# A change to a kernel

A Trainium2 kernel in raw Bass. Each change is traced through the code before it is run; then its result is given, and at the end why.

## The inputs

From the reference program:

~~~python
kernel_name = 'mk_xattn_seq_d1_seqx_r2_0a49e6'
~~~

The reference program's inputs, by name, type and shape:

~~~text
x: float32 [8, 1024, 512]
ctx_1024: float32 [8, 64, 512]
L0_xattn_wq: float32 [512, 512]
L0_xattn_wk: float32 [512, 512]
L0_xattn_wv: float32 [512, 512]
L0_xattn_bq: float32 [512]
L0_xattn_bk: float32 [512]
L0_xattn_bv: float32 [512]
L0_xattn_wo: float32 [512, 512]
L0_xattn_bo: float32 [512]
L0_xattn_ln1_g: float32 [512]
L0_xattn_ln1_b: float32 [512]
L0_xattn_ln2_g: float32 [512]
L0_xattn_ln2_b: float32 [512]
L0_xattn_w1: float32 [512, 2048]
L0_xattn_b1: float32 [2048]
L0_xattn_w2: float32 [2048, 512]
L0_xattn_b2: float32 [512]
~~~

## The kernel

This version passes the check below. Parts that the changes do not touch are left out, as marked.

~~~python
from contextlib import ExitStack
import numpy as np
import concourse.bass as bass
from concourse import mybir
F32 = mybir.dt.float32
F16 = mybir.dt.float16
BF16 = mybir.dt.bfloat16
I32 = mybir.dt.int32
ALU = mybir.AluOpType
ACT = mybir.ActivationFunctionType
AX_X = mybir.AxisListType.X
AX_XY = mybir.AxisListType.XY
P = 128
D = 512
KT = D // P
HEADS = 16
HD = D // HEADS
GH = P // HD
BATCH = 8
SQ = 1024
SC = 64
NCTX = BATCH * SC
FF = 2048
NJ = FF // P
CHUNK = 512
TT = CHUNK // P
HALF = CHUNK // 2
NCHUNK = BATCH * SQ // CHUNK
# ... lines 29 to 31 left out
TINY = 1e-18
# ... lines 33 to 37 left out
PLAN = {
# ... lines 39 to 44 left out
    23: [("V", 0), ("V", 1)], 24: [("V", 2), ("V", 3)],
    25: [("O", 0), ("O", 1), ("G", 0), ("O", 2), ("G", 1), ("D", 0), ("O", 3), ("G", 2), ("D", 1),
         ("G", 3), ("D", 2), ("D", 3)],
    27: [("N", 0), ("N", 1), ("N", 2), ("N", 3)],
# ... lines 49 to 71 stand in the diff
    eng.wait_ge(sem, value)
def cross_attention_block(nc, x, context, wq, wk, wv, bq, bk, bv, wo, bo,
# ... lines 74 to 77 left out
    with ExitStack() as ctx:
        def sb(name, shape, dt):
            return ctx.enter_context(nc.sbuf_tensor(name, shape, dt))
        def sem(name):
            return ctx.enter_context(nc.semaphore(name))
        wq_hi, wq_lo = (sb(n, [P, KT, D], F16) for n in ("wq_hi", "wq_lo"))
        wo_hi, wo_lo = (sb(n, [P, KT, D], F16) for n in ("wo_hi", "wo_lo"))
        PIECE = KT * D
        N1, N2 = FF // D, NJ // KT
# ... lines 87 to 91 left out
        w1_raw = [w2_all[:, :].bitcast(F32)[:, n * PIECE:(n + 1) * PIECE].rearrange("p (k n) -> p k n", k=KT)
                  for n in range(N1)]
        early = [w1_all[:, n * PIECE:(n + 1) * PIECE].rearrange("p (k n) -> p k n", k=KT) for n in range(6)]
        wk_hi, wk_lo, wv_hi, wv_lo, ctxT_hi, ctxT_lo = early
        early_f32 = w1_all[:, 6 * PIECE:].bitcast(F32)
        bv_row = early_f32[:, 0:D]
# ... lines 98 to 109 left out
        q_full = [carve(CHUNK) for _ in range(2)]
# ... lines 111 to 129 left out
        ctx_raw, wk_raw, wv_raw, wq_raw, wo_raw = (raw(raw_at, n) for n in range(5))
        unused = arena[:, gelu_at + PIECE:gelu_at + PIECE + PIECE // 2].bitcast(BF16)
# ... lines 132 to 136 left out
        aT_hi, aT_lo = act_T[:, 0], act_T[:, 1]
        qT_words = sb("qT", [P, 2 * KT * CHUNK], F16)
        qT = qT_words[:, :].rearrange("p (a k n) -> p a k n", a=2, k=KT)
        phl = qT_words[:, :].rearrange("p (t a n) -> p t a n", t=2, a=2)
        qT_hi, qT_lo = qT[:, 0], qT[:, 1]
# ... lines 142 to 148 stand in the diff
        v_sb = sb("v_sb", [P, 2, BATCH, D], F16)
        bo_row = sb("bo_row", [P, D], F32)
        b2_row = sb("b2_row", [P, D], F32)
# ... lines 152 to 154 left out
        W2_ORDER = (2, 3, 0, 1)
        NV = 6 * KT + NJ
        vec_rows = sb("vec_rows", [NV, P], F32)
        cols = sb("cols", [P, NV], F32)
        BQ, BK, G1, B1LN, G2, B2LN, B1F = (KT * n for n in range(7))
        bqp = sb("bqp", [P, KT], F32)
        bkp = sb("bkp", [P, KT], F32)
# ... lines 162 to 181 stand in the diff
        mv = sb("mv", [P, 2 * TT, 2], F32)
        ve = sb("ve", [P, 2 * TT], F32)
# ... lines 184 to 187 left out
        def col(n):
            return scales[:, n:n + 1]
        ff2_ps = ctx.enter_context(nc.psum_tensor("ff2_ps", [P, TT, D], F32))
# ... lines 191 to 200 stand in the diff
        vecs_loaded = sem("vecs_loaded")
        bv_loaded = sem("bv_loaded")
# ... lines 203 to 205 left out
        cols_ps = sem("cols_ps")
        cols_set = sem("cols_set")
# ... lines 208 to 218 stand in the diff
        conv_lo = sem("conv_lo")
        kv_ps = sem("kv_ps")
        wv_scaled = sem("wv_scaled")
        wv_out = sem("wv_out")
        kv_full_set, kv_hi, kv_out = (sem(n) for n in ("kv_full_set", "kv_hi", "kv_out"))
        v_biased = sem("v_biased")
        v_moved = sem("v_moved")
# ... lines 226 to 232 left out
        (t_ps, q_ps, s_ps, v_ps, o_ps, h_ps, ff1_done, ff2_done) = (sem(n) for n in (
            "t_ps", "q_ps", "s_ps", "v_ps", "o_ps", "h_ps", "ff1_done", "ff2_done"))
# ... lines 235 to 239 left out
        t_hi, t_lo, q_out, q_hi, q_lo, s_max, s_sub, e_set, s_sum, s_rec, p_norm = (sem(n) for n in (
            "t_hi", "t_lo", "q_out", "q_hi", "q_lo", "s_max", "s_sub", "e_set", "s_sum", "s_rec", "p_norm"))
# ... lines 242 to 249 left out
        CONV_K = convert_pieces(wk_raw, lambda k: col(AK), wk_hi, wk_lo)
        CONV_Q = convert_pieces(wq_raw, lambda k: gs1[:, k:k + 1], wq_hi, wq_lo)
# ... lines 252 to 259 left out
        CONV_FIRST = len(conversions)
        for piece, n in ((convert_w2, 0), (convert_w1, 1), (convert_w1, 2), (convert_w2, 1), (convert_w1, 3),
                         (convert_w2, 2), (convert_w2, 3)):
# ... lines 263 to 270 stand in the diff
                elif position < 7:
                    n = [2 * position - 5, 2 * position - 4]
                else:
                    n = [position + 2]
# ... lines 275 to 292 left out
        def _(sp):
            sp.dma_start(ctx_raw, ctx_rows).then_inc(ctx_loaded, 16)
            sp.dma_start(wk_raw, wk.rearrange("(k p) n -> p k n", p=P)).then_inc(w_loaded[W_K], 16)
            row = 0
            for v in (bq, bk, ln1_g, ln1_b, ln2_g, ln2_b, b1):
# ... lines 298 to 308 stand in the diff
                for q in range(GH):
                    for e in range(2):
                        at = (8 * s + 2 * q + e) * HD
                        sp.dma_start(wo_raw[q * HD:(q + 1) * HD, 2 * s + e], wo[at:at + HD, :]
                                     ).then_inc(w_loaded[W_O], 16)
# ... lines 314 to 321 left out
            def move_values(n, batches):
                even, odd = slice(batches.start, batches.stop, 2), slice(batches.start + 1, batches.stop, 2)
                sp.wait_ge(kv_out, KT + batches.stop // 2)
                for a in range(2):
                    for half in (slice(0, SC), slice(SC, P)):
                        sp.dma_start(v_sb[half, a, odd, :], v_sb[SC:P, a, even, :]).then_inc(v_moved, 16)
# ... lines 328 to 335 stand in the diff
                sp.dma_start_transpose(pT_blocks[t],
                                       prob_halves(c, t).rearrange("p a n -> p (a n)")).then_inc(z_moved[t], 16)
            def load_x(c, t):
                sp.wait_ge(x1_set, 4 * c + t + 1)
                sp.dma_start(x_sb[:, t], x_tiles[4 * c + (TT + t)]).then_inc(x_loaded[t], 16)
            def move_norm(c, n, into, moved):
                t = n % TT
                sp.wait_ge(n_lo, 8 * c + (n - 7))
                sp.sem_inc(moves_begun, 1)
                sp.dma_start_transpose(into[:, :, :, t * P:(t + 1) * P].rearrange("p a k n -> p (a k) n"),
                                       norm_hl[:, t].rearrange("p a n -> p (a n)")).then_inc(moved[t], 16)
            def slot(c, par, attn, ff, batch):
# ... lines 348 to 356 stand in the diff
                        sp.wait_ge(conv_lo, len(conversions))
                    for t in range(TT):
# ... lines 359 to 376 left out
        def _(pool):
# ... lines 378 to 383 left out
                                    base=0, pattern=[[0, HEADS // 2], [-1, SC]], channel_multiplier=1).then_inc(const_set, 1)
            def rstd_of(c, n):
# ... lines 386 to 400 stand in the diff
            def values_low(n):
# ... lines 402 to 410 stand in the diff
                    for a in range(2):
                        keys = kT_sb[:, a, :, bass.ds(batch * SC, SC)]
                        nc.gpsimd.tensor_tensor(
                            kblk[:, a], keys.unsqueeze(2).to_broadcast([P, KT, 2, SC]),
                            mask_k[:, :].unsqueeze(1).unsqueeze(3).to_broadcast([P, KT, 2, SC]),
                            ALU.mult).then_inc(blk_set, 1)
# ... lines 417 to 424 left out
                def normalise(t):
                    pool.wait_ge(s_rec, 4 * c + t + 1)
                    pr = probs[t].rearrange("p (h k) -> p h k", k=SC)
                    nc.gpsimd.tensor_tensor(pr, pr, rsum[:, t, :].unsqueeze(2).to_broadcast([P, HEADS, SC]),
                                            ALU.mult).then_inc(p_norm, 1)
                def add_b2():
                    pool.wait_ge(ln_out, 8 * c)
                    for t in range(TT):
                        nc.gpsimd.tensor_tensor(x1[1 - par][:, t], x1[1 - par][:, t], b2_row[:, :], ALU.add
                                                ).then_inc(x1b_set, 1)
                if not attn:
# ... lines 436 to 449 stand in the diff
                else:
                    if batch is not None:
                        pool.wait_ge(v_ps, 4 * c)
                        pool.wait_ge(q_ps, 4 * c + 1)
# ... lines 454 to 467 left out
        def _(act):
# ... lines 469 to 475 stand in the diff
                    if n == conv_w1[piece] - KT and piece >= N1 // 2:
                        act.wait_ge(conv_lo, conv_w2[piece - N1 // 2])
                nc.scalar.activation(hi, src, ACT.Copy, scale=scale).then_inc(conv_hi, 1)
# ... lines 479 to 508 stand in the diff
                    done, into, hi = (t_ps, t_hi, aT_hi) if kind == "T" else (h_ps, h_hi, hT[par][:, 0])
                    act.wait_ge(done, 4 * c + t + 1)
                    nc.scalar.activation(hi[:, :, t * P:(t + 1) * P], bank.rearrange("p (k n) -> p k n", k=KT),
                                         ACT.Copy).then_inc(into, 1)
                elif kind in "GA":
                    ahead, n = (0, TT + t) if kind == "G" else (1, t)
                    if ahead and isinstance(c, int) and c == NCHUNK - 1:
# ... lines 516 to 522 stand in the diff
                    act.wait_ge(q_ps, 4 * c + t + 1)
# ... lines 524 to 531 stand in the diff
                    nc.scalar.activation(probs[t], probs[t], ACT.Exp, scale=col(CE)).then_inc(e_set, 1)
                elif kind == "Z":
                    act.wait_ge(p_norm, 4 * c + t + 1)
                    if t < 2:
                        act.wait_ge(s_ps, 4 * c + TT)
                        wait(act, z_moved[t], 16 * c)
# ... lines 538 to 547 left out
            def values_full(n):
                act.wait_ge(kv_ps, KT + n + 1)
                act.wait_ge(kv_out, KT + n - 1)
                nc.scalar.activation(kv_full[n % 2], ff1_ps[:, n % 2, :], ACT.Copy, scale=col(CV)
                                     ).then_inc(kv_full_set, 1)
# ... lines 553 to 571 stand in the diff
                    if first and 2 * g == BIAS_COLUMNS_AT:
                        bias_rows(1, D, bias_rows_sb)
                    if ff and g < NJ:
# ... lines 575 to 577 left out
                        else:
                            wait(act, g_lo, NJ * c + (-NJ))
                        nc.scalar.activation(gelu_full[g % 2], ff1_ps[:, g % 2, :], ACT.Gelu,
                                             bias=b1p[:, g:g + 1], scale=col(C1)).then_inc(g_full, 1)
                    for position in (2 * g, 2 * g + 1):
# ... lines 583 to 598 stand in the diff
            links = [0]
            def link(ins):
                links[0] += 1
                ins.then_inc(chain, 1)
                dve.wait_ge(chain, links[0])
# ... lines 604 to 608 left out
            for h in range(GH):
                last = nc.vector.memset(mask_k[HD * h:HD * (h + 1), h % 2:h % 2 + 1], 1.0)
# ... lines 611 to 644 left out
            def maximum_rows(n):
                w = widths[n]
                dve.wait_ge(rows_ps[n], 1)
                link(nc.vector.reduce_max(row_max[0:w, n:n + 1], turned[n], AX_X))
                nc.vector.tensor_scalar(on_diagonal[0:w, n, 0:w], ident[0:w, 0:w], row_max[0:w, n:n + 1], None,
                                        ALU.mult).then_inc(diagonal_set[n], 1)
# ... lines 651 to 653 left out
            def absmax(n, src, axis=AX_X, done=None):
                nc.vector.tensor_reduce(maxima[:, n:n + 1], src, axis, ALU.max, apply_absolute_value=True
                                        ).then_inc(done or chain, 1)
                links[0] += done is None
            dve.wait_ge(ctx_loaded, 16)
            absmax(MC, ctx_raw, AX_XY)
            dve.wait_ge(w_loaded[W_K], 16)
            absmax(MK, wk_raw, AX_XY)
            dve.wait_ge(cols_ps, 1)
            nc.vector.tensor_copy(cols[:, :], at_ps[:, 0, 0:NV]).then_inc(cols_set, 1)
# ... lines 664 to 674 stand in the diff
                return power[:, first:(first if last is None else last) + 1]
            def r(first, last=None):
                return inverse[:, first:(first if last is None else last) + 1]
            def gm(first, last=None):
                return gmax[:, first:(first if last is None else last) + 1]
            def sc(first, last=None):
                return scales[:, first:(first if last is None else last) + 1]
            def times(out, *terms):
                src, *rest = terms
                if len(rest) == 1:
                    link(nc.vector.tensor_scalar(out, src, rest[0], None, ALU.mult))
                else:
                    link(nc.vector.tensor_scalar(out, src, rest[0], rest[1], ALU.mult, ALU.mult))
            def powers(first, last):
                link(nc.vector.tensor_scalar(a(first, last).bitcast(I32), bounds(first, last).bitcast(I32),
                                             0x7F800000, None, ALU.bitwise_and))
# ... lines 691 to 706 stand in the diff
                dve.wait_ge(ctx_hi, k + 1)
# ... lines 708 to 715 stand in the diff
            def first_stats(t):
# ... lines 717 to 725 stand in the diff
                times(sc(AQ), r(LQ), 2.0 ** 13)
                times(gs1[:, :], cols[:, G1:G1 + KT], col(AQ))
                times(sc(SQY), r(LBQ), 2.0 ** 14)
# ... lines 729 to 769 stand in the diff
                low(aT_lo[:, :, rows], at_ps[:, t % 2, :].rearrange("p (k n) -> p k n", k=KT), 1.0,
                    aT_hi[:, :, rows], t_lo)
                if t < 2:
                    norm_apply(c, t + 2, x_sb[:, t + 2])
            T_step(0, 0)
            T_step(0, 1)
            for n in range(CONV_K, CONV_Q):
# ... lines 777 to 791 stand in the diff
                        w2_scales()
                for n in conversions_at(c, position):
                    convert(n)
            def slot(c, par, attn, ff, batch):
                last = isinstance(c, int) and c == NCHUNK - 1
                def step(kind, t):
                    bank = at_ps[:, t % 2, :]
# ... lines 799 to 888 left out
        def _(pe):
            def triple(out_ap, pairs):
                last, n = None, 3 * len(pairs)
                i = 0
                for (s_hi, s_lo), (m_hi, m_lo) in pairs:
                    for s, m in ((s_hi, m_hi), (s_hi, m_lo), (s_lo, m_hi)):
                        last = nc.tensor.matmul(out_ap, s, m, start=(i == 0), stop=(i == n - 1))
                        i += 1
                return last
            pe.wait_ge(const_set, 1)
            pe.wait_ge(ctx_loaded, 16)
            for k in range(KT):
                for n in range(KT):
                    last = nc.tensor.transpose(ff2_ps[:, k, n * P:(n + 1) * P], ctx_raw[:, n, k * P:(k + 1) * P],
                                               ident[:, :])
            last.then_inc(ctxT_ps, 1)
            pe.wait_ge(vecs_loaded, 7 * 16)
            nc.tensor.transpose(at_ps[:, 0, 0:NV], vec_rows[:, :], ident[0:NV, 0:NV]).then_inc(cols_ps, 1)
# ... lines 907 to 914 stand in the diff
                nc.tensor.matmul(spread[n], ones[0:widths[n], :], on_diagonal[0:widths[n], n, 0:widths[n]],
                                 start=True, stop=True).then_inc(gmax_ps[n], 1)
            def bias_rows(n, ln_b, weight):
                quarter = P // KT
                for k in range(KT):
                    for m in range(KT):
                        w = weight(k, m)
                        last = nc.tensor.matmul(bias_bank[n][m * quarter:(m + 1) * quarter, 0:w.shape[-1]],
                                                cols[:, ln_b + k:ln_b + k + 1].to_broadcast([P, quarter]), w,
                                                start=(k == 0), stop=(k == KT - 1))
                last.then_inc(bias_rows_ps[n], 1)
            def bias_columns(n, width, rows):
                pe.wait_ge(bias_rows_set[n], 1)
                for b in range(width // P):
                    last = nc.tensor.transpose(bias_cols[n][:, b * P:(b + 1) * P], rows[:, b * P:(b + 1) * P],
                                               ident[:, :])
                last.then_inc(biases_ps[n], 1)
            pe.wait_ge(cols_set, 1)
            maximum_rows(0)
# ... lines 934 to 940 stand in the diff
                                               ident[:, :])
                last.then_inc(done, 1)
            def T_step(c, t):
                pe.wait_ge(ln_out, 8 * c + t + 1)
                if t < 2:
                    wait(pe, h_lo, 4 * c + (t - 1))
# ... lines 947 to 979 stand in the diff
                def step(kind, t):
                    bank = at_ps[:, t % 2, :]
                    rows = slice(t * P, (t + 1) * P)
                    if kind == "T":
# ... lines 984 to 993 stand in the diff
                            pe.wait_ge(q_out, 4 * c + (t - 1))
                        triple(bank, [((wq_hi[:, k, rows], wq_lo[:, k, rows]), (aT_hi[:, k], aT_lo[:, k]))
                                      for k in range(KT)]).then_inc(q_ps, 1)
                    elif kind == "S":
# ... lines 998 to 1005 left out
                        for g in range(KT):
                            for i, (s, a) in enumerate(((0, 0), (0, 1), (1, 0))):
                                for e in range(2):
                                    half = slice(SC * e, SC * (e + 1))
                                    last = nc.tensor.matmul(halves(c, t)[:, e, g * P:(g + 1) * P], qT[half, s, g, rows],
# ... lines 1011 to 1041 left out
                    elif kind == "H":
# ... lines 1043 to 1047 left out
                        transposes(xhat[:, t % 2, :], bank, h_ps)
                old = hT[1 - par]
                for g in range(GROUPS):
# ... lines 1051 to 1060 stand in the diff
                            pe.wait_ge(conv_lo, conv_w1[g // KT])
                        if g == 0 and isinstance(c, int) and c == 1:
# ... lines 1063 to 1070 left out
                        cut = slice(g % KT * P, (g % KT + 1) * P)
# ... lines 1072 to 1119 left out
~~~

## The check

Each version is built for the chip and then run in the instruction-level simulator with its race detector on. The run must end, and the outputs must be finite and agree with the reference within bounds. A version can fail by a data race, a semaphore race, a deadlock, NaN or inf, wrong values, a read of memory that it has not written, or a refusal by the build. The simulator fills memory that was never written with NaN and refuses most reads of bytes that still belong to an earlier tile.

## Change 1, to the kernel above

~~~diff
--- before.py
+++ after.py
@@ -49,23 +49,26 @@
     29: [("A", 0), ("A", 1), ("C", 0), ("A", 2)], 30: [("C", 1), ("A", 3), ("C", 2)], 31: [("C", 3)],
 }
 PLAN_FIRST = {
-    0: [("Q", 0)], 1: [("Q", 1)], 2: [("Q", 2)], 3: [("Q", 3)],
-    4: [("S", 0)], 5: [("W", 2)], 6: [("S", 1), ("E", 0), ("U", 0)], 7: [("W", 3)],
-    8: [("S", 2), ("E", 1), ("U", 1)], 9: [("S", 3), ("E", 2), ("U", 2)], 10: [("E", 3), ("U", 3)],
-    12: [("Z", 0), ("L", 0)], 13: [("Z", 1), ("L", 1)], 14: [("Z", 2), ("L", 2)], 15: [("Z", 3), ("L", 3)],
-    16: [("V", 0), ("V", 1)], 17: [("V", 2), ("V", 3)],
+    0: [("Q", 0), ("Q", 1)], 2: [("Q", 2)], 3: [("Q", 3)],
+    4: [("S", 0), ("S", 1)], 5: [("E", 0)], 6: [("U", 0), ("S", 2), ("E", 1)],
+    7: [("W", 0), ("X", 0), ("Y", 0), ("U", 1)], 8: [("S", 3), ("E", 2), ("Z", 0), ("L", 0)],
+    9: [("W", 1), ("U", 2), ("E", 3)], 10: [("X", 1), ("U", 3), ("Z", 1), ("L", 1)],
+    11: [("W", 2), ("X", 2)], 12: [("Z", 2), ("L", 2)], 13: [("W", 3), ("Z", 3), ("L", 3)],
+    14: [("Y", 1)], 15: [("Y", 2)], 16: [("X", 3), ("Y", 3)],
+    17: [("V", 0), ("V", 1)], 18: [("V", 2), ("V", 3)],
     19: [("O", 0)], 20: [("O", 1)], 21: [("O", 2)], 22: [("O", 3)],
     23: [("H", 0)], 24: [("H", 1)], 25: [("H", 2)], 26: [("H", 3)],
     27: [("N", 0), ("N", 1)], 28: [("N", 2), ("N", 3)],
     29: [("A", 0), ("A", 1), ("C", 0), ("A", 2)], 30: [("C", 1), ("A", 3), ("C", 2)], 31: [("C", 3)],
 }
-W1_SUMS_AT = (0, 1, 2)
-W2_SUMS_AT = (3, 4, 20, 21)
+W1_SUMS_AT = (0, 2, 4, 6)
+W2_SUMS_AT = (19, 20, 21, 22)
 BIAS_ROWS_AT, BIAS_COLUMNS_AT = 10, 12
-SCALES_AT = 14
-REDUCE_AT = {2: (12, 14), 3: (24, 26)}
-CONV_FROM = 15
-W2_SCALES_AT = 26
+FF_BIAS_AT, SCALES_AT = 13, 16
+REDUCE_AT = {2: (0, 0), 3: (14, 16), 4: (22, 24)}
+CONV_AT = {13: (0, 1, 2, 3), 17: (4, 5), 18: (6, 7)}
+VALUES_AT = 3
+W2_SCALES_AT = 25
 def wait(eng, sem, value):
     if isinstance(value, int) and value <= 0:
         return
@@ -142,7 +145,7 @@
         phl_spare = norm_hl[:, :, :, :].rearrange("p (u v) a n -> p u (v a n)", u=2).rearrange(
             "p u (a n) -> p u a n", a=2)
         def spare(c, t):
-            return t >= 2
+            return t >= 2 and isinstance(c, int) and c == 0
         def prob_halves(c, t):
             return phl_spare[:, t - 2] if spare(c, t) else phl[:, t % 2]
         kT_sb = sb("kT_sb", [P, 2, KT, NCTX], F16)
@@ -162,20 +165,20 @@
         b1p = sb("b1p", [P, NJ], F32)
         gs1 = sb("gs1", [P, KT], F32)
         gs2 = sb("gs2", [P, KT], F32)
-        MC, MK, MV, MBK, MBV, MQ, MG1, MBQ, MO, MG2, MB1, M1 = range(12)
+        MC, MK, MBK, MG1, MG2, MQ, MBQ, MV, MO, MBV, MB1, M1 = range(12)
         M2 = M1 + N1
-        ROUNDS = (slice(MC, MQ), slice(MQ, MO), slice(MO, M2), slice(M2, M2 + N2))
+        ROUNDS = (slice(MC, MQ), slice(MQ, MV), slice(MV, MB1), slice(MB1, M2), slice(M2, M2 + N2))
         maxima = sb("maxima", [P, M2 + N2], F32)
         gmax = sb("gmax", [P, M2 + N2], F32)
-        row_max = sb("row_max", [P, 4], F32)
-        on_diagonal = sb("on_diagonal", [P, 4, 8], F32)
+        row_max = sb("row_max", [P, 5], F32)
+        on_diagonal = sb("on_diagonal", [P, 5, 8], F32)
         ones = sb("ones", [P, P], F32)
-        LC, LK, LV, LBK, LBV, LQ, LBQ, L1, LO, LBG, L2 = range(11)
+        LC, LK, LBK, LQ, LBQ, LV, LO, LBV, L1, LBG, L2 = range(11)
         bound = sb("bound", [P, 11], F32)
         power = sb("power", [P, 11], F32)
         inverse = sb("inverse", [P, 11], F32)
         tmp = sb("tmp", [P, 2], F32)
-        AC, AK, AV, SK, SV, CK, CV, AQ, SQY, CQ, CE, A1, AO, SG, C1, CO, A2, C2 = range(18)
+        AC, AK, SK, CK, AQ, SQY, CQ, CE, AV, AO, SV, CV, CO, A1, SG, C1, A2, C2 = range(18)
         scales = sb("scales", [P, 18], F32)
         minus_half = sb("minus_half", [P, 1], F32)
         stats = sb("stats", [P, 2 * TT, 6], F32)
@@ -191,10 +194,11 @@
         ff1_ps = ctx.enter_context(nc.psum_tensor("ff1_ps", [P, 2, CHUNK], F32))
         at_ps = ctx.enter_context(nc.psum_tensor("at_ps", [P, 2, CHUNK], F32))
         widths = [r.stop - r.start for r in ROUNDS]
-        turned = [(at_ps[:, 0, :] if n < 2 else ff2_ps[:, 3, :])[0:w, P:2 * P] for n, w in enumerate(widths)]
-        spread = [(at_ps[:, 0, :] if n < 2 else ff2_ps[:, 3, :])[:, 2 * P:2 * P + w] for n, w in enumerate(widths)]
-        bias_bank = (at_ps[:, 1, :], ff1_ps[:, 0, :])
-        bias_cols = (at_ps[:, 0, :], ff1_ps[:, 1, :])
+        round_bank = (at_ps[:, 0, :], ff2_ps[:, 3, :], ff2_ps[:, 3, :], ff2_ps[:, 2, :], ff2_ps[:, 3, :])
+        turned = [bank[0:w, P:2 * P] for bank, w in zip(round_bank, widths)]
+        spread = [bank[:, 2 * P:2 * P + w] for bank, w in zip(round_bank, widths)]
+        bias_bank = (at_ps[:, 1, :], ff2_ps[:, 2, :])
+        bias_cols = (at_ps[:, 0, :], ff2_ps[:, 3, :])
         w_loaded = [sem(f"w_loaded{n}") for n in range(4 + N1 + N2)]
         W_K, W_V, W_Q, W_O, W_1, W_2 = 0, 1, 2, 3, 4, 4 + N1
         ctx_loaded = sem("ctx_loaded")
@@ -208,11 +212,12 @@
         ctxT_ps = sem("ctxT_ps")
         bias_rows_ps, bias_rows_set, biases_ps = ([sem(f"{n}{i}") for i in range(2)] for n in (
             "bias_rows_ps", "bias_rows_set", "biases_ps"))
-        max_ready, scales_ready, rows_ps, diagonal_set, gmax_ps = ([sem(f"{n}{i}") for i in range(4)] for n in (
+        max_ready, scales_ready, rows_ps, diagonal_set, gmax_ps = ([sem(f"{n}{i}") for i in range(5)] for n in (
             "max_ready", "scales_ready", "rows_ps", "diagonal_set", "gmax_ps"))
         sums_ready = sem("sums_ready")
         kv_scales_ready = sem("kv_scales_ready")
         chain = sem("chain")
+        table_set = sem("table_set")
         pool_chain = sem("pool_chain")
         ctx_hi, ctx_lo = sem("ctx_hi"), sem("ctx_lo")
         conv_hi = sem("conv_hi")
@@ -263,8 +268,7 @@
             piece(n)
         def conversions_at(c, position):
             if isinstance(c, int) and c == 0:
-                n = position - CONV_FROM
-                return [CONV_Q + n] if 0 <= n < CONV_FIRST - CONV_Q else []
+                return [CONV_Q + n for n in CONV_AT.get(position, ())]
             if isinstance(c, int) and c == 1:
                 if position < 4:
                     n = [position - 1] if position else []
@@ -298,11 +302,11 @@
                 n = v.shape[0] // P
                 sp.dma_start(vec_rows[row:row + n, :], v.rearrange("(k p) -> k p", p=P)).then_inc(vecs_loaded, 16)
                 row += n
-            sp.dma_start(wv_raw, wv.rearrange("(k p) n -> p k n", p=P)).then_inc(w_loaded[W_V], 16)
-            sp.dma_start(bv_row, bv.rearrange("(a n) -> a n", a=1).to_broadcast([P, D])).then_inc(bv_loaded, 16)
             sp.dma_start(wq_raw, wq.rearrange("(k p) n -> p k n", p=P)).then_inc(w_loaded[W_Q], 16)
             for t in range(TT):
                 sp.dma_start(x_sb[:, t], x_tiles[t]).then_inc(x_loaded[t], 16)
+            sp.dma_start(wv_raw, wv.rearrange("(k p) n -> p k n", p=P)).then_inc(w_loaded[W_V], 16)
+            sp.dma_start(bv_row, bv.rearrange("(a n) -> a n", a=1).to_broadcast([P, D])).then_inc(bv_loaded, 16)
             for v, dst in ((bo, bo_row[:, :]), (b2, b2_row[:, :])):
                 sp.dma_start(dst, v.rearrange("(a n) -> a n", a=1).to_broadcast([P, D])).then_inc(rows_loaded, 16)
             for s in range(2):
@@ -328,8 +332,6 @@
                 sp.wait_ge(v_moved, (6 * n + 4) * 16)
                 for a in range(2):
                     sp.dma_start(v_sb[SC:P, a, even, :], v_sb[0:SC, a, even, :]).then_inc(v_moved, 16)
-            move_values(0, slice(0, 2))
-            move_values(1, slice(2, BATCH))
             def move_probs(c, t):
                 sp.wait_ge(z_lo, 4 * c + t + 1)
                 sp.sem_inc(moves_begun, 1)
@@ -348,9 +350,12 @@
                 first = isinstance(c, int) and c == 0
                 loads = attn and not (isinstance(c, int) and c == NCHUNK - 1)
                 if attn:
+                    if first:
+                        move_values(0, slice(0, 2))
                     for t in range(TT):
                         move_probs(c, t)
-                    if isinstance(c, int) and c == 0:
+                    if first:
+                        move_values(1, slice(2, BATCH))
                         for n in W2_ORDER[2:]:
                             load_w2(n)
                     if isinstance(c, int) and c == 1:
@@ -386,15 +391,15 @@
                 pool.wait_ge(ln_ve, 8 * c + n + 1)
                 nc.gpsimd.tensor_tensor(rstd[:, n:n + 1], ve[:, n:n + 1], minus_half[:, :], ALU.pow
                                         ).then_inc(ln_rstd, 1)
-            for k in range(KT):
-                pool.wait_ge(wv_scaled, k + 1)
-                nc.gpsimd.tensor_tensor(wv_lo[:, k], wv_raw[:, k], wv_hi[:, k], ALU.subtract).then_inc(wv_out, 1)
+            for n in range(2):
+                rstd_of(0, n)
             pool.wait_ge(const_dve, 1)
             for m in range(KT):
                 pool.wait_ge(kv_hi, m + 1)
                 nc.gpsimd.tensor_tensor(kT_sb[:, 1, m], kv_full[m % 2], kT_sb[:, 0, m], ALU.subtract
                                         ).then_inc(kv_out, 1)
-                rstd_of(0, m)
+                if m < 2:
+                    rstd_of(0, 2 + m)
             def values_bias(n):
                 pool.wait_ge(kv_full_set, KT + n + 1)
                 nc.gpsimd.tensor_tensor(kv_full[n % 2], kv_full[n % 2], bv_row, ALU.add).then_inc(v_biased, 1)
@@ -402,9 +407,6 @@
                 pool.wait_ge(kv_hi, KT + n + 1)
                 nc.gpsimd.tensor_tensor(v_sb[:, 1, 2 * n], kv_full[n % 2], v_sb[:, 0, 2 * n], ALU.subtract
                                         ).then_inc(kv_out, 1)
-            for n in range(2):
-                values_bias(n)
-                values_low(n)
             def slot(c, par, attn, ff, batch):
                 first = isinstance(c, int) and c == 0
                 def key_blocks():
@@ -436,14 +438,21 @@
                     add_b2()
                     return
                 if first:
+                    pool.wait_ge(kv_out, KT)
                     key_blocks()
+                    for k in range(KT):
+                        pool.wait_ge(wv_scaled, k + 1)
+                        nc.gpsimd.tensor_tensor(wv_lo[:, k], wv_raw[:, k], wv_hi[:, k], ALU.subtract
+                                                ).then_inc(wv_out, 1)
+                    values_bias(0)
+                    values_low(0)
+                    for t in range(TT):
+                        normalise(t)
                     pool.wait_ge(v_moved, 6 * 16)
                     batch_values()
-                    for n in range(2, KT):
+                    for n in range(1, KT):
                         values_bias(n)
                         values_low(n)
-                    for t in range(TT):
-                        normalise(t)
                     pool.wait_ge(v_moved, 12 * 16)
                     pool.wait_ge(rows_loaded, 2 * 16)
                     add_bo()
@@ -469,7 +478,7 @@
             def convert(n):
                 src, scale, hi, lo = conversions[n]
                 if n == CONV_FIRST:
-                    act.wait_ge(scales_ready[3], 1)
+                    act.wait_ge(scales_ready[4], 1)
                 for piece in range(N2):
                     if n == conv_w2[piece] - KT:
                         act.wait_ge(conv_lo, conv_w1[piece])
@@ -479,30 +488,37 @@
             def magnitudes(n, sums_before):
                 act.wait_ge(w_loaded[n], HEADS * 16 if n == W_O else 16)
                 wait(act, sums_ready, sums_before)
-                src, column = ((wo_raw, MO) if n == W_O else (w1_raw[n - W_1], M1 + n - W_1) if n < W_2 else
+                src, column = ((wq_raw, MQ) if n == W_Q else (wv_raw, MV) if n == W_V else (wo_raw, MO) if n == W_O else (w1_raw[n - W_1], M1 + n - W_1) if n < W_2 else
                                (w2_raw[n - W_2], M2 + n - W_2))
                 nc.scalar.activation(unused, src.rearrange("p k n -> p (k n)"), ACT.Abs,
                                      accum_out=maxima[:, column:column + 1]).then_inc(sums_ready, 1)
             def bias_rows(n, width, into):
                 act.wait_ge(bias_rows_ps[n], 1)
                 nc.scalar.activation(into, bias_bank[n][:, 0:width], ACT.Copy).then_inc(bias_rows_set[n], 1)
+            act.wait_ge(chain, 3)
+            nc.scalar.activation(unused[:, 0:1], minus_half[:, :], ACT.Copy).then_inc(table_set, 1)
+            act.wait_ge(table_set, 1)
+            magnitudes(W_Q, 0)
             act.wait_ge(ctxT_ps, 1)
             act.wait_ge(scales_ready[0], 1)
             for k in range(KT):
                 nc.scalar.activation(ctxT_hi[:, k], ctxT_banks[k], ACT.Copy, scale=col(AC)).then_inc(ctx_hi, 1)
                 convert(k)
-            bias_rows(0, P, q_full[0][:, 0:P])
-            for k in range(KT):
-                nc.scalar.activation(wv_hi[:, k], wv_raw[:, k], ACT.Copy, scale=col(AV))
-                nc.scalar.activation(wv_raw[:, k], wv_raw[:, k], ACT.Copy, scale=col(AV)).then_inc(wv_scaled, 1)
+                if k == 1:
+                    bias_rows(0, P, q_full[0][:, 0:P])
             act.wait_ge(kv_scales_ready, 1)
-            for m in range(KT):
+            def keys_out(m):
                 act.wait_ge(kv_ps, m + 1)
                 if m >= 2:
                     act.wait_ge(kv_out, m - 1)
                 for into, done in ((kv_full[m % 2], kv_full_set), (kT_sb[:, 0, m], kv_hi)):
                     nc.scalar.activation(into, ff1_ps[:, m % 2, :], ACT.Identity,
                                          bias=bkp[:, m:m + 1], scale=col(CK)).then_inc(done, 1)
+            def values_scaled():
+                act.wait_ge(scales_ready[2], 1)
+                for k in range(KT):
+                    nc.scalar.activation(wv_hi[:, k], wv_raw[:, k], ACT.Copy, scale=col(AV))
+                    nc.scalar.activation(wv_raw[:, k], wv_raw[:, k], ACT.Copy, scale=col(AV)).then_inc(wv_scaled, 1)
             def step(c, par, kind, t):
                 bank = at_ps[:, t % 2, :]
                 if kind in "TH":
@@ -516,7 +532,7 @@
                         return
                     act.wait_ge(ln_out, 8 * c + (8 * ahead + n + 1))
                     wait(act, q_moved[t] if kind == "G" else h_moved[t], 16 * c)
-                    if kind == "G" or isinstance(c, int) and c == 0:
+                    if isinstance(c, int) and c == 0:
                         act.wait_ge(z_moved[2 + t // 2], 16 * c + 16)
                     nc.scalar.activation(norm_hl[:, t, 0], xhat[:, t % 2], ACT.Copy).then_inc(n_hi, 1)
                 elif kind == "Q":
@@ -524,8 +540,9 @@
                     wait(act, q_lo, 4 * c + (t - 1))
                     nc.scalar.activation(q_full[t % 2], bank, ACT.Identity, bias=bqp[:, t:t + 1],
                                          scale=col(CQ)).then_inc(q_out, 1)
-                elif kind == "W":
+                elif kind == "X":
                     values_full(t)
+                elif kind == "Y":
                     values_high(t)
                 elif kind == "E":
                     act.wait_ge(s_sub, 4 * c + t + 1)
@@ -553,19 +570,19 @@
             def values_high(n):
                 act.wait_ge(v_biased, n + 1)
                 nc.scalar.activation(v_sb[:, 0, 2 * n], kv_full[n % 2], ACT.Copy).then_inc(kv_hi, 1)
+            keys_out(0)
+            keys_out(1)
             step(0, 0, "T", 0)
             step(0, 0, "T", 1)
-            values_full(0)
+            keys_out(2)
             act.wait_ge(scales_ready[1], 1)
             for n in range(CONV_K, CONV_Q):
                 convert(n)
-            values_high(0)
             step(0, 0, "T", 2)
-            values_full(1)
             step(0, 0, "T", 3)
-            values_high(1)
-            magnitudes(W_O, 0)
-            magnitudes(W_1, 1)
+            keys_out(3)
+            magnitudes(W_V, 1)
+            magnitudes(W_O, 2)
             def slot(c, par, attn, ff, batch):
                 first = isinstance(c, int) and c == 0
                 for g in range(GROUPS):
@@ -583,16 +600,18 @@
                         if attn:
                             for kind, t in plan(c, position):
                                 step(c, par, kind, t)
-                        if first and position == CONV_FROM:
-                            act.wait_ge(scales_ready[2], 1)
+                        if first and position == SCALES_AT + 1:
+                            act.wait_ge(scales_ready[3], 1)
                         for n in conversions_at(c, position):
                             convert(n)
                         if first and position in W1_SUMS_AT:
-                            n = W1_SUMS_AT.index(position) + 1
-                            magnitudes(W_1 + n, n + 1)
+                            n = W1_SUMS_AT.index(position)
+                            magnitudes(W_1 + n, n + 3)
                         if first and position in W2_SUMS_AT:
                             n = W2_SUMS_AT.index(position)
-                            magnitudes(W_2 + W2_ORDER[n], N1 + n + 1)
+                            magnitudes(W_2 + W2_ORDER[n], N1 + n + 3)
+                        if first and position == VALUES_AT:
+                            values_scaled()
             slots(act, slot, loads=True)
         @block.vector
         def _(dve):
@@ -664,11 +683,7 @@
             dve.wait_ge(cols_set, 1)
             absmax(MG1, cols[:, G1:G1 + KT])
             absmax(MBK, cols[:, BK:BK + KT])
-            absmax(MG2, cols[:, G2:G2 + KT])
-            dve.wait_ge(w_loaded[W_V], 16)
-            absmax(MV, wv_raw, AX_XY)
-            dve.wait_ge(bv_loaded, 16)
-            absmax(MBV, bv_row, done=max_ready[0])
+            absmax(MG2, cols[:, G2:G2 + KT], done=max_ready[0])
             def bounds(first, last=None):
                 return bound[:, first:(first if last is None else last) + 1]
             def a(first, last=None):
@@ -691,16 +706,15 @@
                 link(nc.vector.reciprocal(r(first, last), a(first, last)))
             maximum_rows(0)
             maxima_everywhere(0)
-            link(nc.vector.tensor_scalar(bounds(LC, LV), gm(MC, MV), TINY, None, ALU.max))
-            times(tmp[:, :], bounds(LK, LV), bounds(LC), float(D))
-            link(nc.vector.tensor_tensor(bounds(LBK, LBV), tmp[:, :], gm(MBK, MBV), ALU.add))
-            powers(LC, LBV)
-            nc.vector.tensor_scalar(sc(AC, AV), r(LC, LV), 2.0 ** 13, None, ALU.mult).then_inc(scales_ready[0], 1)
+            link(nc.vector.tensor_scalar(bounds(LC, LK), gm(MC, MK), TINY, None, ALU.max))
+            times(tmp[:, 0:1], bounds(LK), bounds(LC), float(D))
+            link(nc.vector.tensor_tensor(bounds(LBK), tmp[:, 0:1], gm(MBK), ALU.add))
+            powers(LC, LBK)
+            nc.vector.tensor_scalar(sc(AC, AK), r(LC, LK), 2.0 ** 13, None, ALU.mult).then_inc(scales_ready[0], 1)
             dve.wait_ge(scales_ready[0], 1)
-            times(sc(SK, SV), r(LBK, LBV), 2.0 ** 14)
-            times(tmp[:, :], r(LBK, LBV), a(LC), 2.0 ** -12)
-            link(nc.vector.tensor_tensor(sc(CK, CV), tmp[:, :], a(LK, LV), ALU.mult))
-            times(bv_row, bv_row, col(SV))
+            times(sc(SK), r(LBK), 2.0 ** 14)
+            times(tmp[:, 0:1], r(LBK), a(LC), 2.0 ** -12)
+            link(nc.vector.tensor_tensor(sc(CK), tmp[:, 0:1], a(LK), ALU.mult))
             nc.vector.tensor_scalar(bkp[:, :], cols[:, BK:BK + KT], col(SK), None, ALU.mult
                                     ).then_inc(kv_scales_ready, 1)
             for k in range(KT):
@@ -708,8 +722,6 @@
                 low(ctxT_lo[:, k], ctxT_banks[k], col(AC), ctxT_hi[:, k], ctx_lo)
                 convert(k)
             def query_bias():
-                dve.wait_ge(w_loaded[W_Q], 16)
-                absmax(MQ, wq_raw, AX_XY)
                 dve.wait_ge(biases_ps[0], 1)
                 link(nc.vector.tensor_tensor(bqp[:, :], bias_cols[0][:, 0:P:P // KT], cols[:, BQ:BQ + KT], ALU.add))
                 absmax(MBQ, bqp[:, :], done=max_ready[1])
@@ -717,9 +729,8 @@
                 dve.wait_ge(x_loaded[t], 16)
                 norm_stats(0, t, x_sb[:, t])
             def query_scales():
-                maximum_rows(1)
                 maxima_everywhere(1)
-                link(nc.vector.tensor_scalar(gm(MQ, MG1), gm(MQ, MG1), TINY, None, ALU.max))
+                link(nc.vector.tensor_scalar(gm(MG1, MQ), gm(MG1, MQ), TINY, None, ALU.max))
                 times(bounds(LQ), gm(MQ), gm(MG1))
                 link(nc.vector.scalar_tensor_tensor(bounds(LBQ), bounds(LQ), LN_BOUND, gm(MBQ), ALU.mult, ALU.add))
                 powers(LQ, LBQ)
@@ -729,41 +740,53 @@
                 times(sc(CQ), r(LBQ), a(LQ), 2.0 ** -9)
                 times(sc(CE), a(LBQ), a(LBK), 2.0 ** -28 * float(HD) ** -0.5)
                 nc.vector.tensor_scalar(bqp[:, :], bqp[:, :], col(SQY), None, ALU.mult).then_inc(scales_ready[1], 1)
+            def value_scales():
+                link(nc.vector.tensor_scalar(bounds(LV, LO), gm(MV, MO), TINY, None, ALU.max))
+                times(tmp[:, 0:1], bounds(LV), bounds(LC), float(P))
+                link(nc.vector.tensor_tensor(bounds(LBV), tmp[:, 0:1], gm(MBV), ALU.add))
+                powers(LV, LBV)
+                times(sc(AV, AO), r(LV, LO), 2.0 ** 13)
+                times(sc(SV), r(LBV), 2.0 ** 14)
+                times(tmp[:, 0:1], r(LBV), a(LC), 2.0 ** -12)
+                link(nc.vector.tensor_tensor(sc(CV), tmp[:, 0:1], a(LV), ALU.mult))
+                times(sc(CO), a(LBV), a(LO), 2.0 ** -27)
+                nc.vector.tensor_scalar(bv_row, bv_row, col(SV), None, ALU.mult).then_inc(scales_ready[2], 1)
+                dve.wait_ge(scales_ready[2], 1)
+            for t in range(2):
+                first_stats(t)
             query_bias()
-            for t in range(TT):
+            maximum_rows(1)
+            for t in range(2, TT):
                 first_stats(t)
-            query_scales()
             for t in range(2):
                 norm_apply(0, t, x_sb[:, t])
+            query_scales()
             def feed_forward_bias():
                 dve.wait_ge(biases_ps[1], 1)
                 link(nc.vector.tensor_tensor(
                     b1p[:, :].rearrange("p (n b) -> p b n", b=KT),
                     bias_cols[1].rearrange("p (b n r) -> p b n r", b=KT, n=N1)[:, :, :, 0],
                     cols[:, B1F:B1F + NJ].rearrange("p (n b) -> p b n", b=KT), ALU.add))
-                absmax(MB1, b1p[:, :], done=max_ready[2])
+                absmax(MB1, b1p[:, :], done=max_ready[3])
             def feed_forward_scales():
                 link(nc.vector.reduce_max(tmp[:, 0:1], gm(M1, M2 - 1), AX_X))
                 link(nc.vector.tensor_scalar(tmp[:, 0:1], tmp[:, 0:1], TINY, None, ALU.max))
                 link(nc.vector.tensor_scalar(tmp[:, 1:2], gm(MG2), TINY, None, ALU.max))
-                link(nc.vector.tensor_scalar(bounds(LO), gm(MO), TINY, None, ALU.max))
                 times(bounds(L1), tmp[:, 0:1], tmp[:, 1:2])
                 link(nc.vector.scalar_tensor_tensor(bounds(LBG), bounds(L1), LN_BOUND, gm(MB1), ALU.mult, ALU.add))
                 powers(L1, LBG)
-                times(sc(A1, AO), r(L1, LO), 2.0 ** 13)
+                times(sc(A1), r(L1), 2.0 ** 13)
                 times(gs2[:, :], cols[:, G2:G2 + KT], col(A1))
                 times(sc(SG), r(LBG), 2.0 ** 14)
-                times(sc(C1), a(L1), 2.0 ** -23)
-                nc.vector.tensor_scalar(sc(CO), a(LBV), a(LO), 2.0 ** -27, ALU.mult, ALU.mult
-                                        ).then_inc(scales_ready[2], 1)
-                dve.wait_ge(scales_ready[2], 1)
+                nc.vector.tensor_scalar(sc(C1), a(L1), 2.0 ** -23, None, ALU.mult).then_inc(scales_ready[3], 1)
+                dve.wait_ge(scales_ready[3], 1)
             def w2_scales():
                 link(nc.vector.reduce_max(bounds(L2), gm(M2, M2 + N2 - 1), AX_X))
                 link(nc.vector.tensor_scalar(bounds(L2), bounds(L2), TINY, None, ALU.max))
                 powers(L2, L2)
                 times(sc(C2), a(LBG), a(L2), 2.0 ** -27)
-                nc.vector.tensor_scalar(sc(A2), r(L2), 2.0 ** 13, None, ALU.mult).then_inc(scales_ready[3], 1)
-                dve.wait_ge(scales_ready[3], 1)
+                nc.vector.tensor_scalar(sc(A2), r(L2), 2.0 ** 13, None, ALU.mult).then_inc(scales_ready[4], 1)
+                dve.wait_ge(scales_ready[4], 1)
             def T_step(c, t):
                 dve.wait_ge(t_hi, 4 * c + t + 1)
                 rows = slice(t * P, (t + 1) * P)
@@ -777,15 +800,19 @@
                 convert(n)
             T_step(0, 2)
             T_step(0, 3)
+            dve.wait_ge(bv_loaded, 16)
+            absmax(MBV, bv_row, done=max_ready[2])
             def aside(c, position):
                 if isinstance(c, int) and c == 0:
-                    if position == BIAS_COLUMNS_AT:
+                    if position == FF_BIAS_AT:
                         feed_forward_bias()
                     for n, (rows_at, spread_at) in REDUCE_AT.items():
                         if position == rows_at:
                             maximum_rows(n)
                         if position == spread_at:
                             maxima_everywhere(n)
+                    if position == 0:
+                        value_scales()
                     if position == SCALES_AT:
                         feed_forward_scales()
                     if position == W2_SCALES_AT:
@@ -907,8 +934,7 @@
             def maximum_rows(n):
                 if n < len(ROUNDS) - 1:
                     pe.wait_ge(max_ready[n], 1)
-                if n >= 2:
-                    pe.wait_ge(sums_ready, N1 + 1 if n == 2 else N1 + N2 + 1)
+                wait(pe, sums_ready, (0, 1, 3, N1 + 3, N1 + N2 + 3)[n])
                 nc.tensor.transpose(turned[n], maxima[:, ROUNDS[n]], ident[:, :]).then_inc(rows_ps[n], 1)
             def maxima_everywhere(n):
                 pe.wait_ge(diagonal_set[n], 1)
@@ -934,7 +960,6 @@
             maxima_everywhere(0)
             pe.wait_ge(w_loaded[W_Q], 16)
             bias_rows(0, B1LN, lambda k, m: wq_raw[:, k, m * P:(m + 1) * P])
-            bias_columns(0, P, q_full[0])
             def transposes(source, bank, done):
                 for k in range(KT):
                     last = nc.tensor.transpose(bank[:, k * P:(k + 1) * P], source[:, k * P:(k + 1) * P],
@@ -947,33 +972,43 @@
                 else:
                     pe.wait_ge(t_lo, 4 * c + (t - 1))
                 transposes(xhat[:, t % 2, :], at_ps[:, t % 2, :], t_ps)
-            pe.wait_ge(ctx_lo, KT)
-            pe.wait_ge(conv_lo, CONV_K)
-            for m in range(KT):
-                if m >= 2:
-                    pe.wait_ge(kv_hi, m - 1)
+            def term(out_ap, k, stationary, moving):
+                for i, (s, m) in enumerate(((0, 0), (0, 1), (1, 0))):
+                    last = nc.tensor.matmul(out_ap, stationary[s], moving[m], start=(k == 0 and i == 0),
+                                            stop=(k == KT - 1 and i == 2))
+                return last
+            def keys(k, m):
                 cut = slice(m * P, (m + 1) * P)
-                triple(ff1_ps[:, m % 2, :], [((wk_hi[:, k, cut], wk_lo[:, k, cut]), (ctxT_hi[:, k], ctxT_lo[:, k]))
-                                             for k in range(KT)]).then_inc(kv_ps, 1)
-                if m == 0:
-                    maximum_rows(1)
-                elif m == 1:
+                return term(ff1_ps[:, m % 2, :], k, (wk_hi[:, k, cut], wk_lo[:, k, cut]), (ctxT_hi[:, k], ctxT_lo[:, k]))
+            for k in range(KT):
+                pe.wait_ge(ctx_lo, k + 1)
+                pe.wait_ge(conv_lo, k + 1)
+                for m in range(2):
+                    last = keys(k, m)
+                    if k == KT - 1:
+                        last.then_inc(kv_ps, 1)
+                if k == 1:
+                    bias_columns(0, P, q_full[0])
+            maximum_rows(1)
+            for m in range(2, KT):
+                pe.wait_ge(kv_hi, m - 1)
+                for k in range(KT):
+                    last = keys(k, m)
+                last.then_inc(kv_ps, 1)
+                if m == 2:
                     maxima_everywhere(1)
-            for t in range(2):
-                T_step(0, t)
-            pe.wait_ge(wv_out, KT)
+                for t in (2 * m - 4, 2 * m - 3):
+                    T_step(0, t)
             def values(n):
                 if n < 2:
                     pe.wait_ge(kv_hi, KT - 1 + n)
                 else:
                     pe.wait_ge(kv_full_set, KT + n - 1)
+                if n == 0:
+                    pe.wait_ge(wv_out, KT)
                 cut = slice(n * P, (n + 1) * P)
                 triple(ff1_ps[:, n % 2, :], [((ctxT_hi[:, k, cut], ctxT_lo[:, k, cut]), (wv_hi[:, k], wv_lo[:, k]))
                                              for k in range(KT)]).then_inc(kv_ps, 1)
-            for t in range(2, TT):
-                values(t - 2)
-                T_step(0, t)
-            pe.wait_ge(conv_lo, CONV_Q)
             pe.wait_ge(const_set, 2)
             pe.wait_ge(const_dve, 1)
             def slot(c, par, attn, ff, batch):
@@ -984,10 +1019,19 @@
                         T_step(c, t)
                     elif kind == "W":
                         values(t)
+                    elif kind == "Q" and c == 0 and t < 2:
+                        if t == 0:
+                            pe.wait_ge(t_lo, 4)
+                            for k in range(KT):
+                                pe.wait_ge(conv_lo, CONV_K + k + 1)
+                                for m in range(2):
+                                    cut = slice(m * P, (m + 1) * P)
+                                    last = term(at_ps[:, m, :], k, (wq_hi[:, k, cut], wq_lo[:, k, cut]),
+                                                (aT_hi[:, k], aT_lo[:, k]))
+                                    if k == KT - 1:
+                                        last.then_inc(q_ps, 1)
                     elif kind == "Q":
-                        if t == 0 and isinstance(c, int) and c == 0:
-                            pe.wait_ge(t_lo, 4)
-                        elif t == 0:
+                        if t == 0:
                             for n in range(TT):
                                 pe.wait_ge(q_moved[n], 16 * c)
                         elif t >= 2:
@@ -1051,10 +1095,8 @@
                     if isinstance(c, int) and c == 0 and 2 * g == BIAS_ROWS_AT:
                         for n in range(N1):
                             pe.wait_ge(w_loaded[W_1 + n], 16)
-                        pe.wait_ge(kv_full_set, KT + 3)
                         bias_rows(1, B2LN, lambda k, m: w1_raw[m][:, k])
                     if isinstance(c, int) and c == 0 and 2 * g == BIAS_COLUMNS_AT:
-                        pe.wait_ge(kv_full_set, KT + 4)
                         bias_columns(1, D, bias_rows_sb)
                     if ff and g < NJ:
                         if g % KT == 0 and isinstance(c, int) and c == 1:
~~~

### Trace

1. Hunks in order.
 - The first-slot plan, sum positions, `REDUCE_AT`, `CONV_AT` and `VALUES_AT` change.
 - `spare` holds only for chunk 0. The maxima, bound and scale indices are renumbered, and there are five rounds.
 - Rounds 1 to 4 and bias 1 use `ff2_ps` banks 2 and 3. The semaphore lists grow to five, and `table_set` is new.
 - SP loads `wv` later, and `move_values` enters the slot.
 - Pool runs the `wv_lo` and value work in the slot.
 - ACT takes sums of wq and wv. `keys_out` is split, X and Y replace W, and one z_moved wait narrows.
 - DVE gets `value_scales` and a new prelude order.
 - PE interleaves keys and Q0/Q1 by k and drops two kv_full_set waits.

2. Indices. Rounds are 0:5, 5:7, 7:10, 10:15 and 15:19, with widths 5, 2, 3, 5, 4, all at most 8. `powers(LC,LBK)` covers 0..2, (LQ,LBQ) 3..4, (LV,LBV) 5..7, (L1,LBG) 8..9, and L2 is 10. Each bound is written first. `sc(AV,AO)` is adjacent, like `r(LV,LO)`. These close.

3. Sums. ACT increments sums_ready for Q (1), V (2), O (3), W1 (4..7) and W2 (8..11). PE waits for 0, 1, 3, 7 and 11. The ACT waits are 0, 1, 2, then 3..6, then 7..10. The counts match.

4. Does a sum break the value bound? The sum S for one partition covers 4×512 elements, so a column sum is at most P·S. `times(tmp, LV, LC, float(P))` is right. Looser powers make the scaled numbers smaller, by some 2^8, yet fp16 hi plus lo still resolves near 2^-25 absolute. Values stay accurate.

5. New early reads of minus_half. ACT waits `chain >= 3`; Pool's first `rstd_of(0,0)` now precedes `const_dve`. Pool waits ln_ve, incremented by a later DVE instruction, and the Trainium skill gives VectorE a strict FIFO queue. The memset line itself is left out. The third printed chain increment is absmax(MG1), after the constants section, so nothing printed contradicts the order.

6. Prelude cycle check.
 - PE bias_rows(0) needs only W_Q and cols. ACT drains it after k=1, and PE runs `bias_columns(0)` after ctx_lo>=2 and conv_lo>=2, both produced before that ACT wait matters.
 - DVE finishes k=3, runs stats 0 and 1, then waits biases_ps[0]. PE `maximum_rows(1)` waits max_ready[1] and sums 1.
 - DVE norm_apply 0 and 1 need rstd 1 and 2, which Pool issues first. rstd 3 and 4 follow kv_hi 1 and 2 from keys_out(0) and keys_out(1), before ACT needs T0.
 - PE m=2 waits kv_hi>=1, then T0 and T1; m=3 waits kv_hi>=2, then T2 and T3. ACT keys_out(2) needs kv_ps 3 and kv_out 1. No cycle.

7. PSUM in the prelude. Keys 0 and 1 accumulate in separate `ff1_ps` banks, each starting once at k=0, i=0. Round 1 writes `ff2_ps` bank 3, which held ctxT. PE has waited ctx_lo>=4, so ACT and DVE reads there are over. at_ps bank 0 passes to T0 after max_ready[1], which follows DVE's read of bias_cols[0]. Closed.

8. First slot, Q. PE waits t_lo 4 and conv_lo CONV_K+k+1, then gives two q_ps increments at k=3 into banks 0 and 1, in order. The empty t=1 step adds nothing. Q2 still waits q_out. The removed CONV_Q wait is replaced by these.

9. Value chain.
 - ACT `values_scaled` at 3 waits scales_ready[2], set by DVE at position 0 after round 2 (max_ready[2] and sums 3, both from the prelude).
 - Pool makes wv_out 4, and PE W0 at 7 waits kv_hi>=3 and wv_out>=4. X0 waits kv_ps 5 and kv_out 3. Pool bias 0 waits kv_full_set 5, Y0 waits v_biased 1, and low 0 waits kv_hi 5. Then Pool normalises; Z0 at 8 waits p_norm 1.
 - Middle: X2 at 11 waits kv_ps 7 and kv_out 5, both available. Pool reaches bias 1 after four normalises and v_moved 96. SP issues those moves on kv_out 5, before any move_probs.
 - Last: Y1 at 14 allows kv_out 6, Y2 at 15 v_biased 3, X3 waits kv_ps 8 and kv_out 6, Y3 waits v_biased 4. SP's second move waits kv_out 8. No cycle.

10. Could w1 conversion overwrite live early tensors in `w1_all`? wk, wv, ctxT and bv_row all lie there. The first w1 piece converts at 17 and 18, over wk, and the others in chunk 1. ACT X3 at 16 has waited kv_ps 8, so PE finished with wk, wv and ctxT. Y3 has waited v_biased 4, so Pool finished with bv_row. ACT also waits scales_ready[3] at 17, before converting. This closes exactly.

11. Bias 1 and late rounds. PE drops kv_full_set waits because bias moved off `ff1_ps`. Bias rows in bank 2 are read by ACT, and bias_rows_set guards bank 3's transpose. DVE reads bank 3 at 13 and sets max_ready[3], which round 3 in bank 2 waits for. Round 4 returns to bank 3 after that. Round 2's bank 3 read precedes DVE's Q2 and Q3 work, hence S. `halves` is left out, so S's exact banks are not printed.

12. Round 4 at 22 with a W2 sum also at 22: can PE wait ahead of an O step ACT depends on? The ACT step code printed has no O branch, but lines 538 to 547 and PE's placement are left out. The printed lines do not form a cycle.

13. `spare`. For chunk 0 the A writers of norm_hl are covered by `if isinstance(c, int) and c == 0`. In later chunks Z2 and Z3 now use `phl[:, t % 2]`, so they must follow z_moved[t-2]. The t>=2 branch is left out; `spare(c, t)` already took the chunk as argument. Next-chunk qT writes follow V, which consumes moved probabilities. Nothing printed fails.

14. `unused` is written earlier, while raws live. It is at gelu_at+PIECE, apart from raw_at by name; the layout is left out. SP, w2: the sums moved to 19..22, after wv_raw is freed, and kv_out 8 precedes the last loads.

15. Forecast. The semaphore counts, banks and reuse points close. The riskiest new access is w1 conversion over wk, closed by X3's kv_ps wait. What remains is a possible race in the unseen sharing of phl or the arena. A pass is the likelier result.

Verdict before the run: it passes the check (chance of passing: 73 in 100).

### Result

The version passed the check.

## Why change 1 passed

A near version failed with a semaphore race:

~~~text
SemaphoreRace: SP (I-113) increments semaphore 168:v_moved from 96 to 112 and is not ordered after Pool (I-625)'s wait for it >= 96, which can be met by SP (I-98) (incremented it to 80), SP (I-99) (incremented it to 96) and also by SP (I-99) (incremented it to 96) and this update: on hardware the wait may pass after either.
~~~

From that version to this one:

~~~diff
--- before.py
+++ after.py
@@ -449,9 +449,9 @@
                     for t in range(TT):
                         normalise(t)
+                    pool.wait_ge(v_moved, 6 * 16)
+                    batch_values()
                     for n in range(1, KT):
                         values_bias(n)
                         values_low(n)
-                    pool.wait_ge(v_moved, 6 * 16)
-                    batch_values()
                     pool.wait_ge(v_moved, 12 * 16)
                     pool.wait_ge(rows_loaded, 2 * 16)
~~~

The easiest place to break is the count on `v_moved`. `move_values(0, slice(0, 2))` waits for `kv_out` 5 and adds 4 and then 2 increments of 16, which makes 96. `move_values(1, slice(2, BATCH))` waits for `kv_out` KT + 4 = 8, and its first DMA takes the count to 112. Pool itself makes `kv_out` 6, 7 and 8 in `values_low(1)` to `values_low(3)`. Here `pool.wait_ge(v_moved, 6 * 16)` stands in front of that loop, so no increment past 96 can be issued before the wait has passed.

In the near version the loop ran first. `kv_out` could reach 8, and SP could issue I-113 while Pool had yet to wait. The message names exactly this: I-625's wait for 96 can be met by I-98 and I-99, or by I-99 and the update to 112.

The rule in the message is that a later increment which could also meet a wait must be ordered after that wait or after the increments that the wait counted; I-113 was ordered after neither. The Trainium skill's DMA page gives the chip reason: two DMAs in flight on one semaphore can fill each other's count, so 96 need not mean that the first six have landed. The near version on a chip is not run; a stale read in `batch_values()` is possible there.

The trace in hindsight. The forecast was right, but no step asked the deciding question. Step 9 holds the facts: Pool reaches "bias 1 after four normalises and v_moved 96", and "SP's second move waits kv_out 8". It concludes only "No cycle" and never asks whether 112 could come before the wait for 96. Step 15 ranks the conversion over `wk` as riskiest and misses this wait.

Steps 5, 10, 11, 12, 13 and 14 lean on left-out lines (the memset, the conversion list, `halves`, the O branch, the Z branch, the arena layout), and step 4's "some 2^8" is a guess. The pass settles the doubts of steps 13 and 14 for the checker only.

To carry over. When work is moved around a wait on a semaphore that several DMA groups share, find what releases the next group and check that this release comes only after the wait for the earlier count, or after the increments which that wait counts. A search for cycles alone does not show it.
